# Layer-1 weight scaling and the edge-window validity test moved from the vector engine to GpSimd

A Trainium2 kernel in raw Bass, reviewed for correctness before it was run.

## The reference

~~~python
import numpy as np
import jax
import jax.numpy as jnp
def _softmax(x, axis=-1):
    return jax.nn.softmax(x, axis=axis)
def _gelu(x):
    return jax.nn.gelu(x, approximate=True)
def _silu(x):
    return jax.nn.silu(x)
def _sigmoid(x):
    return jax.nn.sigmoid(x)
def _layernorm(x, axis=-1, eps=1e-05):
    m = jnp.mean(x, axis=axis, keepdims=True)
    v = jnp.var(x, axis=axis, keepdims=True)
    return (x - m) / jnp.sqrt(v + eps)
def _scatter_add(tgt, idx, src, axis=0):
    return tgt.at[idx].add(src)
def _segment_sum(src, seg, n):
    return jax.ops.segment_sum(src, seg, n)
kernel_name = 'mk_gnn_resnorm_d1_gnn_r16_6e1e0a'
def setup_inputs(seed: int=0):
    np.random.seed(seed)
    _w = jnp.asarray
    def _rec_inputs():
        import jax
        import jax.numpy as jnp
        _gk = jax.random.key(seed)
        x = -0.0008691 + 1 * jax.random.normal(jax.random.fold_in(_gk, 1), (3125, 128), jnp.float32)
        _s = jax.random.randint(jax.random.fold_in(_gk, 2), (50000,), 0, 3125, jnp.int32)
        _d = jax.random.randint(jax.random.fold_in(_gk, 3), (50000,), 0, 3125, jnp.int32)
        _loop = jnp.arange(3125, dtype=jnp.int32)
        src = jnp.concatenate([_s, _d, _loop])
        dst = jnp.concatenate([_d, _s, _loop])
        _o = jnp.argsort(dst, stable=True)
        src = src[_o]
        dst = dst[_o]
        return (x, src, dst)
    x, src, dst = _rec_inputs()
    def _L0_gnn_setup():
        import jax, jax.numpy as jnp
        import numpy as np
        N = 625
        E = 10000
        IN = 128
        H1, C1 = (4, 128)
        H2, C2 = (2, 128)
        def transformer_conv(x, src, dst, Wq, bq, Wk, bk, Wv, bv, Ws, bs, H, C, concat):
            n = x.shape[0]
            q = (x @ Wq + bq).reshape(n, H, C)
            k = (x @ Wk + bk).reshape(n, H, C)
            v = (x @ Wv + bv).reshape(n, H, C)
            alpha = jnp.einsum('ehc,ehc->eh', q[dst], k[src]) / jnp.sqrt(jnp.float32(C))
            amax = jax.ops.segment_max(alpha, dst, num_segments=n)
            amax = jax.lax.stop_gradient(jnp.where(jnp.isfinite(amax), amax, 0.0))
            p = jnp.exp(alpha - amax[dst])
            denom = jax.ops.segment_sum(p, dst, num_segments=n) + 1e-16
            out = jax.ops.segment_sum(p[:, :, None] * v[src], dst, num_segments=n)
            out = out / denom[:, :, None]
            out = out.reshape(n, H * C) if concat else out.mean(axis=1)
            return out + x @ Ws + bs
        key = jax.random.key(seed)
        ks = jax.random.split(key, 20)
        w = lambda k, s: jax.random.normal(k, s, jnp.float32) * 0.02
        inp = {'x': jax.random.normal(ks[0], (N, IN), jnp.float32), 'edge_index': jax.random.randint(ks[1], (2, E), 0, N, jnp.int32), 'Wq1': w(ks[2], (IN, H1 * C1)), 'bq1': w(ks[3], (H1 * C1,)), 'Wk1': w(ks[4], (IN, H1 * C1)), 'bk1': w(ks[5], (H1 * C1,)), 'Wv1': w(ks[6], (IN, H1 * C1)), 'bv1': w(ks[7], (H1 * C1,)), 'Ws1': w(ks[8], (IN, H1 * C1)), 'bs1': w(ks[9], (H1 * C1,)), 'Wq2': w(ks[10], (H1 * C1, H2 * C2)), 'bq2': w(ks[11], (H2 * C2,)), 'Wk2': w(ks[12], (H1 * C1, H2 * C2)), 'bk2': w(ks[13], (H2 * C2,)), 'Wv2': w(ks[14], (H1 * C1, H2 * C2)), 'bv2': w(ks[15], (H2 * C2,)), 'Ws2': w(ks[16], (H1 * C1, C2)), 'bs2': w(ks[17], (C2,))}
        return inp
    _L0_gnn_all = _L0_gnn_setup()
    _L0_gnn_in = {k: v for k, v in _L0_gnn_all.items() if k in ('Wq1', 'bq1', 'Wk1', 'bk1', 'Wv1', 'bv1', 'Ws1', 'bs1', 'Wq2', 'bq2', 'Wk2', 'bk2', 'Wv2', 'bv2', 'Ws2', 'bs2')}
    del _L0_gnn_all
    return {'x': x, 'src': src, 'dst': dst, 'L0_gnn_Wq1': _L0_gnn_in['Wq1'], 'L0_gnn_bq1': _L0_gnn_in['bq1'], 'L0_gnn_Wk1': _L0_gnn_in['Wk1'], 'L0_gnn_bk1': _L0_gnn_in['bk1'], 'L0_gnn_Wv1': _L0_gnn_in['Wv1'], 'L0_gnn_bv1': _L0_gnn_in['bv1'], 'L0_gnn_Ws1': _L0_gnn_in['Ws1'], 'L0_gnn_bs1': _L0_gnn_in['bs1'], 'L0_gnn_Wq2': _L0_gnn_in['Wq2'], 'L0_gnn_bq2': _L0_gnn_in['bq2'], 'L0_gnn_Wk2': _L0_gnn_in['Wk2'], 'L0_gnn_bk2': _L0_gnn_in['bk2'], 'L0_gnn_Wv2': _L0_gnn_in['Wv2'], 'L0_gnn_bv2': _L0_gnn_in['bv2'], 'L0_gnn_Ws2': _L0_gnn_in['Ws2'], 'L0_gnn_bs2': _L0_gnn_in['bs2']}
def reference(x, src, dst, L0_gnn_Wq1, L0_gnn_bq1, L0_gnn_Wk1, L0_gnn_bk1, L0_gnn_Wv1, L0_gnn_bv1, L0_gnn_Ws1, L0_gnn_bs1, L0_gnn_Wq2, L0_gnn_bq2, L0_gnn_Wk2, L0_gnn_bk2, L0_gnn_Wv2, L0_gnn_bv2, L0_gnn_Ws2, L0_gnn_bs2):
    import jax
    import jax.numpy as jnp
    def _L0_gnn_ref(x, edge_index, Wq1, bq1, Wk1, bk1, Wv1, bv1, Ws1, bs1, Wq2, bq2, Wk2, bk2, Wv2, bv2, Ws2, bs2):
        import jax, jax.numpy as jnp
        import numpy as np
        N = 625
        E = 10000
        IN = 128
        H1, C1 = (4, 128)
        H2, C2 = (2, 128)
        def transformer_conv(x, src, dst, Wq, bq, Wk, bk, Wv, bv, Ws, bs, H, C, concat):
            n = x.shape[0]
            q = (x @ Wq + bq).reshape(n, H, C)
            k = (x @ Wk + bk).reshape(n, H, C)
            v = (x @ Wv + bv).reshape(n, H, C)
            alpha = jnp.einsum('ehc,ehc->eh', q[dst], k[src]) / jnp.sqrt(jnp.float32(C))
            amax = jax.ops.segment_max(alpha, dst, num_segments=n)
            amax = jax.lax.stop_gradient(jnp.where(jnp.isfinite(amax), amax, 0.0))
            p = jnp.exp(alpha - amax[dst])
            denom = jax.ops.segment_sum(p, dst, num_segments=n) + 1e-16
            out = jax.ops.segment_sum(p[:, :, None] * v[src], dst, num_segments=n)
            out = out / denom[:, :, None]
            out = out.reshape(n, H * C) if concat else out.mean(axis=1)
            return out + x @ Ws + bs
        src, dst = (edge_index[0], edge_index[1])
        h = transformer_conv(x, src, dst, Wq1, bq1, Wk1, bk1, Wv1, bv1, Ws1, bs1, H1, C1, True)
        h = jax.nn.relu(h)
        out = transformer_conv(h, src, dst, Wq2, bq2, Wk2, bk2, Wv2, bv2, Ws2, bs2, H2, C2, False)
        return out
    edge_index = jnp.stack([src, dst])
    x = _layernorm(x + _L0_gnn_ref(x, edge_index, L0_gnn_Wq1, L0_gnn_bq1, L0_gnn_Wk1, L0_gnn_bk1, L0_gnn_Wv1, L0_gnn_bv1, L0_gnn_Ws1, L0_gnn_bs1, L0_gnn_Wq2, L0_gnn_bq2, L0_gnn_Wk2, L0_gnn_bk2, L0_gnn_Wv2, L0_gnn_bv2, L0_gnn_Ws2, L0_gnn_bs2), axis=-1)
    return x
_drawn_inputs = setup_inputs
def setup_inputs(seed=0):
    import zlib
    import numpy as np
    out = dict(_drawn_inputs(seed))
    spreads = {}
    factors = {'L0_gnn_Wq1': 8.0,
     'L0_gnn_bq1': 8.0,
     'L0_gnn_Wk1': 8.0,
     'L0_gnn_bk1': 64.0,
     'L0_gnn_Wv1': 4.489,
     'L0_gnn_bv1': 7.583,
     'L0_gnn_bs1': 8.0,
     'L0_gnn_Wq2': 8.0,
     'L0_gnn_bq2': 40.597,
     'L0_gnn_Wk2': 8.0,
     'L0_gnn_bk2': 64.0,
     'L0_gnn_bv2': 4.539,
     'L0_gnn_bs2': 2.871}
    for name, (base, spread) in spreads.items():
        noise = np.random.default_rng([zlib.crc32(name.encode()), seed]).standard_normal(out[name].shape)
        drawn = base * np.exp(spread * noise) if base else spread * noise
        out[name] = jnp.asarray(drawn.astype(out[name].dtype))
    for name, factor in factors.items():
        out[name] = (out[name] * factor).astype(out[name].dtype)
    return out
~~~

## The kernel before

This version passed the check below.

Parts that the change does not touch are left out, as marked.

~~~python
import math
from contextlib import ExitStack
import concourse.bass as bass
import concourse.mybir as mybir
F32 = mybir.dt.float32
F16 = mybir.dt.float16
BF16 = mybir.dt.bfloat16
I32 = mybir.dt.int32
ALU = mybir.AluOpType
ACT = mybir.ActivationFunctionType
AX = mybir.AxisListType
N = 3125
TP = 125
NT = N // TP
C = 128
H1, H2 = 4, 2
E = 103125
CE = 125
NCH = E // CE
CG = 11
CP = NCH // CG
PT = 4
PW = PT * TP
PIECES = [(a, min(a + PW, N)) for a in range(0, N, PW)]
NP = len(PIECES)
JW = 4 * C
JPIECES = [(a, min(a + JW, N)) for a in range(0, N, JW)]
FB = 16
CUTS = ((0, 512), (512, 1024), (1024, 1536), (1536, 2048), (2048, 2432), (2432, 2816), (2816, N))
HALVES = ((0, 1), (2, 3))
ND = 4
NQ = len(CUTS) - ND
EXP_PARTS = ((0, 1), (2, 3), (4, 5, 6))
LEAD = 5
NORM_GROUPS = ((0, 12), (12, 23), (23, NT))
STORES_AT = {(14, 0): ((0, 6),), (14, 1): ((6, 12),), (24, 1): ((12, 18),), (NT, 0): ((18, 23), (23, NT))}
NORMS_AT = {(13, h, k): (6 * h + k - 1,) for h in range(2) for k in range(1, 7)}
NORMS_AT.update({(24, h, k): tuple(range(12 + 6 * h + k - 1, min(23, 12 + 6 * h + k))) for h in range(2) for k in range(1, 7)})
ROW_SPLIT = ((0, 112), (112, TP))
WD = 6
CB = 150
CA = -(-N // CB)
ROWS = WD * CA
WB = 6
KW = 2
PAIR = 2
BIG = 1.5 * 2.0 ** 23
NBAT = -(-N // (WD * WB))
WG = 5
NWP = WG * C
SLOTS = KW * C
PER_BANK = 512 // CB
BANKS_PER = WB // PER_BANK
PAIRS = 2
LARGEST_AFTER, LISTS_AFTER, BOUNDS_AT, SCALE_AFTER, ROOT_AT, KV_FROM, CHECK_AFTER = 1, 5, 4, 7, 8, 15, 17
LISTS_AT = (9, 10, 12, 13)
HOTS = 3
LOGS = 4
UNIT_BANKS = 3
SOON = 4
LOG_SPLIT = ((0, 112), (112, ROWS))
SLOW = 3
MID = 1600.0
FAR = 300.0
STEEP = 2.0 ** 100
NO_COUNT = 2.0 ** -60
SCALE = float(C) ** -0.5
TINY = 1e-30
NO_EDGE = 1e28
P_UP = 2.0 ** 14
LOG_P_UP = math.log(P_UP)
V_UP = 2.0 ** 12
EXPONENT = 0x7F800000
INVERSE = 254 << 23
EPS_DENOM = 1e-16
EPS_NORM = 1e-5
def wait(eng, sem, value):
    if not (isinstance(value, int) and value <= 0):
        eng.wait_ge(sem, value)
def blocks_in(cut):
    return range(cut[0] // C, -(-cut[1] // C))
def width_of(b):
    return min(C, N - b * C)
def build(nc, x, src, dst, Wq1, bq1, Wk1, bk1, Wv1, bv1, Ws1, bs1,
          Wq2, bq2, Wk2, bk2, Wv2, bv2, Ws2, bs2, out):
    mask_dram = nc.dram_tensor("mask_scratch", (NBAT * WB * WD, CA * CB), F32, kind="Internal").ap()
    hT_dram = nc.dram_tensor("hT_scratch", (C, H1, N), F32, kind="Internal").ap()
    with ExitStack() as ctx:
        def sb(name, shape, dt=F32):
            return ctx.enter_context(nc.sbuf_tensor(name, shape, dt))
        ident = sb("ident", [C, C])
        s_seen = ctx.enter_context(nc.semaphore("wait_seen"))
        h_max = sb("h_max", [C, H1, NT, 1])
        with ExitStack() as lay:
            def sb1(name, shape, dt=F32):
                return lay.enter_context(nc.sbuf_tensor(name, shape, dt))
# ... lines 97 to 111 left out
        with ExitStack() as lay:
            def sb2(name, shape, dt=F32):
                return lay.enter_context(nc.sbuf_tensor(name, shape, dt))
# ... lines 115 to 127 left out
class Scales:
    def __init__(self, nc, sb, sem, layer, H, KC, W, v_row, bias_cols, v_back, abs_w, up, bank, ident):
        self.nc, self.H, self.KC, self.W = nc, H, KC, W
        self.v_row, self.cols = v_row, bias_cols
        self.v_back, self.abs_w, self.bank, self.ident = v_back, abs_w, bank, ident
        self.top = sb(f"feature_max{layer}", [C, KC])
        self.top_b = sb(f"feature_max_b{layer}", [C, KC, C])
        self.abs_rows = sb(f"bias_rows{layer}", [C, 3, H * C])
        self.up = up
        names = ("abs_weights", "feature_bounds", "bounds_summed", "ratio", "root", "scales", "scale_columns", "scaled")
        (self.s_abs, self.s_top, self.s_bound, self.s_ratio, self.s_root, self.s_up, self.s_colp, self.s_scaled) = (
            sem(f"{n}_ready{layer}") for n in names)
    def magnitudes(self, act):
        for i in range(3):
            act.activation(self.abs_w[:, i, :, :], self.W[i][:, :, :], ACT.Abs).then_inc(self.s_abs, 1)
            act.activation(self.abs_rows[:, i, :], self.v_row[:, :] if i == 2 else self.abs_rows[:, i, :], ACT.Abs).then_inc(self.s_abs, 1)
    def root(self, act):
        act.wait_ge(self.s_ratio, 1)
        act.activation(self.up[:, 0, :], self.up[:, 0, :], ACT.Sqrt).then_inc(self.s_root, 1)
    def bounds(self, pe):
        pe.wait_ge(self.s_abs, 6)
        pe.wait_ge(self.s_top, 1)
        for i in range(3):
            for k in range(self.KC):
                last = pe.matmul(self.bank[i][:, 0:self.H * C], self.top_b[:, k, :], self.abs_w[:, i, k, :],
                                 start=k == 0, stop=k == self.KC - 1)
            last.then_inc(self.s_bound, 1)
    def columns(self, pe):
        pe.wait_ge(self.s_up, 1)
        for i in range(2):
            for h in range(self.H):
                n = i * self.H + h
                last = pe.matmul(self.bank[4][:, n:n + 1], self.up[0:1, i, h * C:(h + 1) * C], self.ident[0:1, 0:1],
                                 start=True, stop=True)
        last.then_inc(self.s_colp, 1)
    def largest(self, dve, link, features):
        link(dve.tensor_reduce(self.top[:, :], features, AX.XY, ALU.max, apply_absolute_value=True))
        dve.tensor_copy(self.top_b[:, :, :], self.top[:, :].unsqueeze(2).broadcast_to([C, self.KC, C])
                        ).then_inc(self.s_top, 1)
    def power(self, dve, link, to, of):
        link(dve.tensor_scalar(to.bitcast(I32), of.bitcast(I32), EXPONENT, None, ALU.bitwise_and))
    def inverse(self, dve, link, to, of, sem=None):
        link(dve.tensor_scalar(to.bitcast(I32), of.bitcast(I32), -1, INVERSE, ALU.mult, ALU.add), sem)
    def scale(self, dve, link):
        self.scale_bounds(dve, link)
        self.scale_weights(dve, link)
        self.scale_columns(dve, link)
    def scale_bounds(self, dve, link):
        up, bound, H = self.up, self.abs_rows, self.H
        for i in range(3):
            dve.wait_ge(self.s_bound, i + 1)
            ins = dve.scalar_tensor_tensor(bound[:, i, :], self.bank[i][:, 0:H * C], TINY, bound[:, i, :], ALU.max, ALU.add)
        link(ins)
        self.power(dve, link, up[:, 0, :], bound[:, 0, :])
        self.inverse(dve, link, up[:, 0, :], up[:, 0, :])
        dve.tensor_tensor(up[:, 0, :], bound[:, 1, :], up[:, 0, :], ALU.mult).then_inc(self.s_ratio, 1)
        self.power(dve, link, self.v_back[:, :], bound[:, 2, :])
        self.inverse(dve, link, up[:, 2, :], self.v_back[:, :])
        dve.tensor_scalar(self.v_back[:, :], self.v_back[:, :], 1.0 / (V_UP * P_UP), None, ALU.mult)
        link(dve.tensor_scalar(up[:, 2, :], up[:, 2, :], V_UP, None, ALU.mult))
    def scale_weights(self, dve, link):
        up, H = self.up, self.H
        dve.wait_ge(self.s_root, 1)
        self.power(dve, link, up[:, 0, :], up[:, 0, :])
        self.inverse(dve, link, up[:, 1, :], up[:, 0, :], self.s_up)
        for i in (0, 2, 1):
            w = self.W[i]
            factor = up[:, i, :].unsqueeze(1).broadcast_to([C, self.KC, H * C])
            dve.tensor_tensor(w[:, :, :], w[:, :, :], factor, ALU.mult).then_inc(self.s_scaled, 1)
        dve.tensor_tensor(self.v_row[:, :], self.v_row[:, :], up[:, 2, :], ALU.mult).then_inc(self.s_scaled, 1)
    def scale_columns(self, dve, link):
        H = self.H
        dve.wait_ge(self.s_colp, 1)
        for i in range(2):
            b = self.cols[i]
            dve.tensor_tensor(b[:, :], b[:, :], self.bank[4][:, i * H:(i + 1) * H], ALU.mult).then_inc(self.s_scaled, 1)
        self.wait_scaled(dve)
    def wait_weights(self, eng):
        eng.wait_ge(self.s_scaled, 2)
    def wait_rows(self, eng):
        eng.wait_ge(self.s_scaled, 4)
    def wait_scaled(self, eng):
        eng.wait_ge(self.s_scaled, 6)
def mask_and_projections(nc, x, src, dst, Wk, bk, Wv, bv, Wq, bq, Ws, bs,
                         ident, L, mask_dram):
    xT, KT, V = L["featT"], L["KT"], L["V"]
    with ExitStack() as ctx:
        def sb(name, shape, dt=F32):
            return ctx.enter_context(nc.sbuf_tensor(name, shape, dt))
        def sem(name):
            return ctx.enter_context(nc.semaphore(name))
        Wk_sb, Wv_sb = sb("Wk1_sb", [C, 1, H1 * C]), sb("Wv1_sb", [C, 1, H1 * C])
        bk_sb, bv_sb = sb("bk1_sb", [C, H1]), sb("bv1_sb", [C, H1 * C])
        abs_w = sb("abs_w1", [C, 3, 1, H1 * C])
        k_room = L["K_room"][:, :].bitcast(F32)
        xres = k_room[0:TP, 0:NT * C].rearrange("p (t c) -> p t c", c=C)
        up_at = (H1 - 1) * N
        up = k_room[:, up_at:up_at + 3 * H1 * C].rearrange("c (i n) -> c i n", i=3)
        minus = sb("minus_ident", [C, C], F16)
        hot = sb("hot", [C, HOTS, PAIR * WB * KW * (ROWS + CB)], BF16)
        rel = sb("rel", [C, 2, NWP * KW, 2], F16)
        row_iota, col_iota = sb("row_iota", [C, ROWS], F16), sb("col_iota", [C, CB], F16)
        log = sb("log", [ROWS, LOGS, WB * CB])
        zeros = sb("zeros", [1, 512], BF16)
        pick = sb("pick", [96, C], BF16)
# ... lines 233 to 235 left out
        bias_high = [k_room[0:96, bias_at + (2 + i) * 256:bias_at + (3 + i) * 256].bitcast(BF16) for i in range(2, 4)]
        tiny = sb("tiny", [ROWS, 1])
        last_i, last = sb("last_i", [CP, CG], I32), sb("last", [CP, CG])
        first_dst = sb("first_dst", [CP, NWP], F16)
# ... lines 240 to 248 left out
        got = [late(10, 3, I32)[:, 0:WG * SLOTS], late(13, 3, I32)[:, 0:WG * SLOTS]]
        digit = late(16, 3, F32)[:, 0:WG * SLOTS]
        row_v, col_v = late(19, 3, F32)[:, 0:WG * SLOTS], late(22, 3, F32)[:, 0:WG * SLOTS]
        probe = late(7, 2, I32)[:, 0:WG * CE]
        lower = late(0, 2, F32)[:, 0:WG * CE]
        valid = late(3, 3, F32)[:, 0:WG * SLOTS]
        ends_i = hot[0:CP, 1, 0:4 * CG * CE].bitcast(I32).rearrange("p (a n) -> p a n", a=2)
        ends_f = ends_i.bitcast(F32)
        high = hot[0:CP, 2, 0:2 * CG * CE].bitcast(F32)
        listed = rel[:, :, :, :].rearrange("e a n b -> e (a n b)").bitcast(F32)
        row_of, col_of = listed[0:CE, 0:NCH], listed[0:CE, NCH:2 * NCH]
        batch_iota = abs_w[0:CE, 0, 0, 0:WB * ROWS // 2].bitcast(F16)
        base = abs_w[0:CE, 1, 0, 0:NBAT]
        hot_flat = hot[0:CE, :, :].rearrange("e r n -> e (r n)")
        SH = WB * ROWS + CB
        slow_rows = [hot_flat[:, i * SH:i * SH + WB * ROWS] for i in range(2 * SLOW)]
        slow_cols = [hot_flat[:, i * SH + WB * ROWS:(i + 1) * SH] for i in range(2 * SLOW)]
        banks = ctx.enter_context(nc.psum_tensor("mask_banks", [C, 8, 512], F32))
        bank = [banks[:, i, :] for i in range(8)]
# ... lines 268 to 275 left out
        s_got = [[sem(f"window_{end}{n}_loaded") for n in range(WG)] for end in ("dst", "src")]
        s_list, s_lp = sem("edge_values_ready"), sem("edge_values_in_psum")
        s_rel = [sem("row_values_ready"), sem("column_values_ready")]
        s_in, s_inp, s_many = sem("inside_ready"), sem("inside_in_psum"), sem("many_ready")
        s_hot, s_cnt, s_log = sem("hot_ready"), sem("count_in_psum"), sem("logarithm_ready")
        s_stored = [sem(f"mask_stored{i}") for i in range(LOGS)]
        s_pad = sem("value_pad_cleared")
        s_part, s_parts = sem("bias_part_chain"), sem("bias_parts_ready")
        s_up, s_hi = sem("unit_in_psum"), sem("unit_hi_ready")
        s_lowp, s_lo = sem("unit_low_in_psum"), sem("unit_low_ready")
        s_rows = sem("bias_rows_loaded")
        s_ends, s_ends_list, s_ep, s_e = (sem(n) for n in ("edge_lists_loaded", "edge_lists_converted", "ends_in_psum", "ends_ready"))
        s_ghot, s_gfree, s_gcnt, s_glog, s_gstored = (sem(n) for n in (
            "general_hot_ready", "general_hot_free", "general_count_in_psum", "general_log_free", "general_mask_stored"))
        scales = Scales(nc, sb, sem, 1, H1, 1, (Wk_sb, L["Wq"], Wv_sb), bv_sb,
                        (bk_sb, L["bq"]), L["v_back"], abs_w, up, [bank[5], bank[6], bank[7], None, bank[6]], ident)
        XG = 4
        x_groups = [range(a, min(a + XG, NT)) for a in range(0, NT, XG)]
        EG = 6
        e_groups = [(w, g, min(g + EG, CG)) for w in range(2) for g in range(0, CG, EG)]
        EB, LIST_BANKS, CHUNK_BANK = (5, 6), (7, 4), 4
        LOG_STORED = 16 * len(LOG_SPLIT)
        HALF = PAIR * WB * KW * ROWS
        CONSTS = 9
        KU = H1 * NP
        UNITS = KU + NT
# ... lines 302 to 323 left out
        LAST_AT = NBAT - 2
# ... lines 325 to 334 left out
        with nc.Block() as block:
            @block.sync
            def _(sp):
# ... lines 338 to 347 left out
                for i, b in enumerate((bk, bq)):
                    sp.dma_start(scales.abs_rows[:, i, :], b.partition_broadcast(C)).then_inc(s_rows, 16)
                sp.dma_start(bv_sb[:, :], bv.partition_broadcast(C)).then_inc(s_rows, 16)
                with nc.allow_non_contiguous_dma("small bias columns"):
# ... lines 352 to 365 left out
            def _(act):
# ... lines 367 to 374 left out
                def unit(m, part):
                    psum, *to = unit_parts(m)
                    act.wait_ge((s_up, s_lowp)[part], m + 1)
                    kind, t = order[m]
                    if kind == "V" and part == 0:
# ... lines 380 to 394 left out
                act.wait_ge(s_rows, 48)
                scales.magnitudes(act)
                act.wait_ge(s_const, 5)
                for b in range(NBAT):
                    if b in LISTS_AT:
                        column_values(LISTS_AT.index(b) + 1)
                    if b == ROOT_AT:
                        scales.root(act)
                    if b == KV_FROM:
                        scales.wait_scaled(act)
                    logarithm(b)
                    if b in unit_of:
                        unit(unit_of[b], 0)
                    if low_of(b) is not None:
                        unit(low_of(b), 1)
                act.wait_ge(s_late, 32)
# ... lines 411 to 432 left out
            def _(pool):
# ... lines 434 to 443 left out
                pool.memset(tiny[:, :], NO_COUNT).then_inc(s_const, 1)
                pool.iota(row_iota[:, :], [[1, ROWS]], base=0, channel_multiplier=0,
                          allow_small_or_imprecise_dtypes=True).then_inc(s_const, 1)
                pool.iota(col_iota[:, :], [[1, CB]], base=0, channel_multiplier=0,
                          allow_small_or_imprecise_dtypes=True).then_inc(s_const, 1)
                pool.wait_ge(s_chunk, 1)
                def load_probe(n):
                    pool.indirect_dma_start(probe[:, n * CE:(n + 1) * CE], None, dst.rearrange("(c e) -> c e", e=CE),
                                            bass.IndirectOffsetOnAxis(ap=chunk_i[:, n:n + 1], axis=0)).then_inc(s_probe[n], 16)
                def load_slots(n):
                    for which, ends in enumerate((dst, src)):
                        pool.indirect_dma_start(got[which][:, n * SLOTS:(n + 1) * SLOTS], None,
                                                ends.rearrange("(e one) -> e one", one=1),
                                                bass.IndirectOffsetOnAxis(ap=start_i[:, n:n + 1], axis=0)
                                                ).then_inc(s_got[which][n], 16)
                load_probe(0)
                pool.wait_ge(s_chunk, 2)
                load_probe(1)
                pool.wait_ge(s_start, 1)
                load_slots(0)
                for n in range(2, WG):
                    load_probe(n)
                pool.wait_ge(s_start, 2)
                for n in range(1, WG):
                    load_slots(n)
                pool.wait_ge(s_ident, 1)
                pool.tensor_scalar(minus[:, :], ident[:, :], -1.0, None, ALU.mult).then_inc(s_minus, 1)
                pool.wait_ge(scales.s_bound, 3)
                pool.iota(batch_iota, [[1, WB * ROWS]], base=0, channel_multiplier=0,
                          allow_small_or_imprecise_dtypes=True).then_inc(s_const, 1)
                pool.iota(base, [[-WB * ROWS, NBAT]], base=0, channel_multiplier=0,
                          allow_small_or_imprecise_dtypes=True).then_inc(s_const, 1)
                pool.memset(pick[:, :], 0.0).then_inc(s_part, 1)
                pool.wait_ge(s_part, 1)
                for i in range(3):
                    pool.memset(pick[32 * i:32 * i + 1, :], 1.0).then_inc(s_parts, 1)
                scales.wait_rows(pool)
                pool.wait_ge(s_parts, 3)
                bias = bv_sb[0:96, :]
                pool.tensor_copy(bias_high[0], bias).then_inc(s_part, 1)
                pool.wait_ge(s_part, 2)
                pool.tensor_copy(bias_parts[0:32, :], bias_high[0][0:32, :]).then_inc(s_parts, 1)
                pool.tensor_tensor(bias_left, bias, bias_high[0], ALU.subtract).then_inc(s_part, 1)
                pool.wait_ge(s_part, 3)
                pool.tensor_copy(bias_high[1], bias_left).then_inc(s_part, 1)
                pool.wait_ge(s_part, 4)
                pool.tensor_copy(bias_parts[32:64, :], bias_high[1][32:64, :]).then_inc(s_parts, 1)
                pool.tensor_tensor(bias_parts[64:96, :], bias_left[64:96, :], bias_high[1][64:96, :], ALU.subtract).then_inc(s_parts, 1)
            @block.vector
            def _(dve):
                chain = [0]
                def link(ins, sem=None):
                    chain[0] += sem is None
                    ins.then_inc(sem or s_dve, 1)
                    dve.wait_ge(sem or s_dve, chain[0] if sem is None else 1)
                dve.memset(zeros[:, :], 0.0).then_inc(s_log, PAIRS)
                dve.memset(many[:, :], 0).then_inc(s_glog, PAIRS)
                dve.wait_ge(s_last, 16)
                link(dve.tensor_scalar(last[:, :], last_i[:, :], -MID, None, ALU.add))
                dve.wait_ge(s_const, 3)
                def chunks_below(w0, w1, g0, g1):
                    for g in range(g0, g1):
                        dve.tensor_scalar(below[:, g, w0 * C:w1 * C], first_dst[:, w0 * C:w1 * C], last[:, g:g + 1], None,
                                          ALU.is_gt).then_inc(s_below, 1)
                def first_chunks(w0, w1):
                    dve.wait_ge(s_chunkp, w1)
                    link(dve.tensor_scalar(chunk_f[:, w0:w1], chunks_psum(w0)[:, w0:w1], float(NCH - 1), None, ALU.min))
                    dve.tensor_copy(chunk_i[:, w0:w1], chunk_f[:, w0:w1]).then_inc(s_chunk, 1)
                chunks_below(0, 1, 0, CG)
                chunks_below(1, WG, 0, SOON)
                first_chunks(0, 1)
                chunks_below(1, WG, SOON, CG)
                first_chunks(1, WG)
                def first_slots(g0, g1):
                    for n in range(g0, g1):
                        dve.wait_ge(s_probe[n], 16)
                    G = g1 - g0
                    e0, e1 = g0 * CE, g1 * CE
                    link(dve.tensor_tensor(lower[:, e0:e1].rearrange("p (n e) -> p n e", n=G),
                                           probe[:, e0:e1].rearrange("p (n e) -> p n e", n=G),
                                           window_dst[:, g0:g1].unsqueeze(2).broadcast_to([C, G, CE]), ALU.is_lt))
                    link(dve.tensor_reduce(skip[:, g0:g1], lower[:, e0:e1].rearrange("p (n e) -> p n e", n=G), AX.X, ALU.add))
                    link(dve.scalar_tensor_tensor(skip[:, g0:g1], chunk_f[:, g0:g1], float(CE), skip[:, g0:g1], ALU.mult, ALU.add))
                    dve.tensor_scalar(start_i[:, g0:g1], skip[:, g0:g1], float(E - SLOTS), None, ALU.min).then_inc(s_start, 1)
                def slot_values(g0, g1):
                    for n in range(g0, g1):
                        for which in range(2):
                            dve.wait_ge(s_got[which][n], 16)
                    G = g1 - g0
                    a, b = g0 * SLOTS, g1 * SLOTS
                    link(dve.tensor_scalar(digit[:, a:b], got[1][:, a:b], 1.0 / CB, 0.5 / CB - 0.5, ALU.mult, ALU.add))
                    link(dve.tensor_scalar(digit[:, a:b], digit[:, a:b], BIG, BIG, ALU.add, ALU.subtract))
                    row3, dst3 = (v[:, a:b].rearrange("p (n e) -> p n e", n=G) for v in (row_v, got[0]))
                    link(dve.tensor_tensor(row3, dst3, window_dst[:, g0:g1].unsqueeze(2).broadcast_to([C, G, SLOTS]), ALU.subtract))
                    dve.scalar_tensor_tensor(row_v[:, a:b], row_v[:, a:b], float(CA), digit[:, a:b], ALU.mult, ALU.add).then_inc(s_list, 1)
                    dve.scalar_tensor_tensor(col_v[:, a:b], digit[:, a:b], -float(CB), got[1][:, a:b], ALU.mult, ALU.add).then_inc(s_list, 1)
                def row_values(n):
                    dve.wait_ge(s_lp, n + 1)
                    dve.tensor_scalar(window_values(0, n), psum_values(0), -FAR, FAR, ALU.max, ALU.min).then_inc(s_rel[0], 1)
                def hots(d):
# ... lines 544 to 547 left out
                    n = len(windows) * KW
                    for kind, (iota, width) in enumerate(((row_iota, ROWS), (col_iota, CB))):
                        values = rel[:, kind, windows[0] * KW:windows[0] * KW + n, :]
                        dve.tensor_tensor(
                            hot[:, d % HOTS, kind * HALF:kind * HALF + n * width].rearrange("e (n m two) -> e n m two", n=n, two=2),
                            iota[:, :].rearrange("e (m two) -> e m two", two=2).unsqueeze(1).broadcast_to([C, n, width // 2, 2]),
                            values.unsqueeze(2).broadcast_to([C, n, width // 2, 2]), ALU.is_equal).then_inc(s_hot, 1)
                first_slots(0, 1)
                slot_values(0, 1)
                row_values(0)
                dve.wait_ge(s_const, 7)
                for b in range(NBAT):
                    if b % PAIR == 0:
                        hots(b // PAIR)
                    if b == 0:
                        first_slots(1, WG)
                    if b == LARGEST_AFTER:
                        dve.wait_ge(s_xt, len(x_groups))
                        scales.largest(dve, link, xT[:, :, :].rearrange("c k (t n) -> c k t n", n=TP))
                    if b == LISTS_AFTER:
                        slot_values(1, WG)
                    if b - 1 in LISTS_AT:
                        row_values(LISTS_AT.index(b - 1) + 1)
                    if b == SCALE_AFTER:
                        dve.wait_ge(s_bias, 32)
                        scales.scale_bounds(dve, link)
                    if b == ROOT_AT + 1:
                        scales.scale_weights(dve, link)
                    if b == ROOT_AT + 5:
                        scales.scale_columns(dve, link)
                    if b == CHECK_AFTER:
                        link(dve.tensor_scalar(valid, row_v, float(ROWS), None, ALU.is_lt))
                        link(dve.scalar_tensor_tensor(valid, row_v, 0.0, valid, ALU.is_ge, ALU.mult))
                        dve.tensor_reduce(inside[:, :], valid, AX.X, ALU.add).then_inc(s_in, 1)
                    if b == CHECK_AFTER + 4:
                        dve.wait_ge(s_inp, 1)
                        dve.tensor_scalar(many[:, :], bank[CHUNK_BANK][0:1, 511:512], float(E), None, ALU.is_lt).then_inc(s_many, 1)
                        dve.memset(V[:, NT - 1, :, :, :], 0.0).then_inc(s_pad, 1)
                def ends_on_partitions(which):
                    for n, (of, g0, g1) in enumerate(e_groups):
                        if of == which:
                            dve.wait_ge(s_ep, n + 1)
                            to = (row_of, col_of)[which].rearrange("e (p g) -> e g p", g=CG)[:, g0:g1, :]
                            dve.tensor_copy(to, bank[EB[n % 2]][0:CE, 0:(g1 - g0) * CP].rearrange("e (g p) -> e g p", p=CP)
                                            ).then_inc(s_e, 1)
                dve.wait_ge(s_many, 1)
                is_many = dve.value_load(many[0:1, 0:1], min_val=0, max_val=1)
                with dve.If(is_many > 0):
                    dve.wait_ge(s_ends, 32)
                    dve.wait_ge(s_cnt, NBAT)
                    dve.wait_ge(s_const, CONSTS)
                    link(dve.tensor_scalar(high, ends_i[:, 1, :], 1.0 / CB, 0.5 / CB - 0.5, ALU.mult, ALU.add))
                    link(dve.tensor_scalar(high, high, BIG, BIG, ALU.add, ALU.subtract))
                    dve.scalar_tensor_tensor(ends_f[:, 0, :], ends_i[:, 0, :], float(CA), high, ALU.mult, ALU.add
                                             ).then_inc(s_ends_list, 1)
                    dve.scalar_tensor_tensor(ends_f[:, 1, :], high, -float(CB), ends_i[:, 1, :], ALU.mult, ALU.add
                                             ).then_inc(s_ends_list, 1)
                    for which in range(2):
                        ends_on_partitions(which)
                    dve.wait_ge(s_e, len(e_groups))
                    def general_hots(b, c, u):
                        for i in range(SLOW):
# ... lines 610 to 612 left out
                            ins = dve.tensor_scalar(slow_cols[u * SLOW + i], col_iota[0:CE, :], col_of[:, bass.ds(chunk, 1)],
                                                    None, ALU.is_equal)
                        ins.then_inc(s_ghot, 1)
                    with dve.Fori(0, NBAT) as b:
# ... lines 617 to 623 left out
            def _(pe):
# ... lines 625 to 631 left out
                def list_transposes(n):
                    pe.wait_ge(s_list, 2 if n == 0 else 4)
                    for i in range(2):
                        wait(pe, s_rel[i], n)
                    if n > 0:
                        pe.wait_ge(scales.s_ratio, 1)
                    for i, values in enumerate((row_v, col_v)):
                        for k in range(KW):
                            ins = pe.transpose(bank[LIST_BANKS[i]][:, k * C:(k + 1) * C],
                                               values[:, n * SLOTS + k * C:n * SLOTS + (k + 1) * C], ident[:, :])
                    ins.then_inc(s_lp, 1)
                def unit(m):
# ... lines 644 to 650 left out
                    else:
# ... lines 652 to 655 left out
                        ins = pe.matmul(psum[0:r, :], pick[:, 0:r], bias_parts[:, :], start=False, stop=True,
                                        skip_group_check=True)
                    ins.then_inc(s_up, 1)
                def unit_low(m):
                    psum, hi, _ = unit_parts(m)
# ... lines 661 to 674 left out
                for b in range(NBAT):
# ... lines 676 to 695 left out
                    if b == KV_FROM:
                        scales.wait_weights(pe)
                        for kind in range(2):
                            pe.wait_ge(s_rel[kind], WG)
# ... lines 700 to 706 left out
                with pe.If(is_many > 0):
# ... lines 708 to 717 left out
                    def general_batch(b, u):
# ... lines 719 to 721 left out
                        CS = NCH // SLOW
# ... lines 723 to 742 left out
def projections2(nc, x, bs2, xres, Wk, bk, Wv, bv, Wq, bq, Ws, L, hT_dram, h_max, ident):
    hT, KT, V = L["featT"], L["KT"], L["V"]
    with ExitStack() as ctx:
        def sb(name, shape, dt=F32):
            return ctx.enter_context(nc.sbuf_tensor(name, shape, dt))
        def sem(name):
            return ctx.enter_context(nc.semaphore(name))
# ... lines 750 to 754 left out
        bank = [ctx.enter_context(nc.psum_tensor(f"proj_bank{i}", [C, 512], F32)) for i in range(5)]
# ... lines 756 to 765 left out
        with nc.Block() as block:
            @block.sync
            def _(sp):
# ... lines 769 to 771 left out
                for i, b in enumerate((bk, bq)):
                    sp.dma_start(scales.abs_rows[:, i, :], b.partition_broadcast(C)).then_inc(s_rows, 16)
                sp.dma_start(bv_sb[:, :], bv.partition_broadcast(C)).then_inc(s_rows, 16)
                for p, (a, b) in enumerate(JPIECES):
# ... lines 776 to 780 left out
            def _(act):
# ... lines 782 to 788 left out
                scales.root(act)
                scales.wait_scaled(act)
                for n in range(H2 * NP):
                    h, (a, b) = n % H2, JPIECES[n // H2]
# ... lines 793 to 808 left out
            def _(dve):
                chain = [0]
                def link(ins, sem=None):
                    chain[0] += sem is None
                    ins.then_inc(sem or s_dve, 1)
                    dve.wait_ge(sem or s_dve, chain[0] if sem is None else 1)
                link(dve.memset(V[:, NT - 1, :, :, :], 0.0))
                scales.largest(dve, link, h_max[:, :, :, :])
# ... lines 817 to 840 left out
            def _(pe):
                scales.bounds(pe)
                scales.columns(pe)
                scales.wait_weights(pe)
                n = 0
                for p, (a, b) in enumerate(JPIECES):
# ... lines 847 to 861 left out
def attention(nc, layer, H, KC, L, mask_dram, ident, s_seen, done=(), hT_dram=None, h_max=None, xres=None, y=None, stats=None, out=None):
    featT, KT, V, v_back, Wq, Ws, bq = (L[n] for n in ("featT", "KT", "V", "v_back", "Wq", "Ws", "bq"))
    W = H * C if layer == 1 else C
    with ExitStack() as ctx:
        def sb(name, shape, dt=F32):
            return ctx.enter_context(nc.sbuf_tensor(f"{name}_l{layer}", shape, dt))
        def bank(name):
            return ctx.enter_context(nc.psum_tensor(f"{name}_l{layer}", [C, 512], F32))
        def sem(name):
            return ctx.enter_context(nc.semaphore(f"{name}_l{layer}"))
        q_now = sb("q_now", [C, 2, TP])
        QT = sb("QT", [C, 2, 2, C], F16)
# ... lines 874 to 890 left out
        S = [bank(f"score{i}") for i in range(3)]
        T = [bank(f"transposed{i}") for i in range(2)]
# ... lines 893 to 914 left out
        EP = len(EXP_PARTS)
        FIRST = ((0, CUTS[1][1]), (CUTS[1][1], N))
        s_first = [sem("mask_first_a"), sem("mask_first_b")]
        PART_PIECES = ((0, 1), (2, 3), (4, 5), (6,)) if layer == 1 else ((0, 1, 2, 3), (4, 5, 6))
        MASK_PARTS = [(CUTS[pieces[0]][0], CUTS[pieces[-1]][1]) for pieces in PART_PIECES]
        CLEAR_AT = ({(0, 2): 0, (0, 5): 1, (1, 2): 2, (1, 5): 3, (2, 1): 4, (2, 4): 5, (2, 6): 6} if layer == 1 else
                    {(1, 1): 0, (1, 3): 1, (1, 4): 2, (1, 6): 3, (0, 1): 4, (0, 3): 5, (0, 5): 6})
        CLEAR_AHEAD = {p: 2 if layer == 2 and p in PART_PIECES[0] else 1 for p in range(NP)}
# ... lines 923 to 945 left out
        with nc.Block() as block:
# ... lines 947 to 1007 left out
            def _(pool):
# ... lines 1009 to 1022 left out
                def finish(t, h):
                    s = t * H + h
                    o = summed[:, h % 2, :]
                    pool.wait_ge(s_sum, s + 1)
                    pool.tensor_tensor(o, o, v_back[0:TP, h * C:(h + 1) * C], ALU.mult).then_inc(s_back, 1)
                    pool.wait_ge(s_w2, s + 1)
                    pool.wait_ge(s_back, s + 1).then_inc(s_seen, 1)
                    pool.tensor_scalar(o, o, weight[:, h % 2:h % 2 + 1], None, ALU.mult).then_inc(s_wtd, 1)
                    pool.wait_ge(s_skip, t + 1)
                    pool.wait_ge(s_wtd, s + 1)
# ... lines 1033 to 1130 left out
            def _(dve):
                def clear_mask(t, p):
# ... lines 1133 to 1138 left out
                    piece = mask[:, t % 2, a:b]
                    dve.scalar_tensor_tensor(piece, piece, STEEP, piece, ALU.mult, ALU.min).then_inc(s_cleared, 1)
                def masked_scores(s, h, p, parity):
                    a, b = CUTS[p]
# ... lines 1143 to 1152 left out
                    if p == NP - 1:
# ... lines 1154 to 1156 left out
                        wait(dve, s_w2, s - 1)
                        dve.tensor_scalar(neg_max[:, h % 2:h % 2 + 1], neg_top[:, :], LOG_P_UP, None, ALU.add).then_inc(s_max, 1)
                def low_part(s, h, q):
                    n = len(blocks_in(CUTS[ND + q]))
# ... lines 1161 to 1163 left out
                def weights(s, h, k):
# ... lines 1165 to 1167 left out
                    if k == 2:
                        dve.wait_ge(s_steps, 3 * s + 1)
                        dve.tensor_scalar(denom[:, :], all_total[:, :], (1.0 if layer == 1 else float(H2)) / P_UP,
                                          EPS_DENOM, ALU.mult, ALU.add).then_inc(s_steps, 1)
                    if k == 3:
                        dve.wait_ge(s_steps, 3 * s + 2)
                        dve.reciprocal(inv[:, :], denom[:, :]).then_inc(s_steps, 1)
                    if k == 4:
                        dve.wait_ge(s_steps, 3 * s + 3)
                        wait(dve, s_wtd, s - 1)
                        dve.tensor_scalar(weight[:, h % 2:h % 2 + 1], neg_max[:, h % 2:h % 2 + 1], NO_EDGE, inv[:, 0:1],
                                          ALU.is_lt, ALU.mult).then_inc(s_w2, 1)
                def value_sum(s, h):
                    dve.wait_ge(s_fv, ND * (s + 1))
# ... lines 1182 to 1200 left out
                def normed_rows(t):
                    g = next(n for n, (a, b) in enumerate(NORM_GROUPS) if a <= t < b)
                    dve.wait_ge(s_inv, g + 1)
                    dve.tensor_scalar(y[:, t, :], y[:, t, :], moments[:, t, 0:1], dev[:, t:t + 1],
                                      ALU.subtract, ALU.mult).then_inc(s_normed, 1)
                def tile(t, i, parity):
                    for h in range(H):
# ... lines 1208 to 1358 left out
_INS = ["x", "src", "dst"] + ["L0_gnn_" + a + b + n for n in "12" for a, b in
                              (("W", "q"), ("b", "q"), ("W", "k"), ("b", "k"), ("W", "v"), ("b", "v"), ("W", "s"), ("b", "s"))]
def kernel(**inputs):
# ... lines 1362 to 1367 left out
    for name in _INS:
        a = _np.ascontiguousarray(inputs[name])
        arrays[f"in_{name}"] = a
        args.append(nc.dram_tensor(f"in_{name}", a.shape, _mybir.dt.from_np(a.dtype), kind="ExternalInput").ap())
    args.append(nc.dram_tensor("out", (N, C), F32, kind="ExternalOutput").ap())
# ... lines 1373 to 1376 left out
~~~

## The change

The vector engine is the busy engine while the layer-1 mask is built, so work that does not have to run there moves to GpSimd. The four in-place multiplications of the weights and the value-bias row become `multiply_weights(eng)`. Layer 1 issues it from GpSimd once the scales are ready, while layer 2 still issues it from the vector engine. GpSimd also computes the 0/1 `valid` array, reusing `digit` as scratch, which leaves the vector engine only the final reduction.

~~~diff
--- before.py
+++ after.py
@@ -170,8 +170,9 @@
         link(dve.tensor_scalar(to.bitcast(I32), of.bitcast(I32), -1, INVERSE, ALU.mult, ALU.add), sem)
     def scale(self, dve, link):
         self.scale_bounds(dve, link)
         self.scale_weights(dve, link)
+        self.multiply_weights(dve)
         self.scale_columns(dve, link)
     def scale_bounds(self, dve, link):
         up, bound, H = self.up, self.abs_rows, self.H
         for i in range(3):
@@ -189,13 +190,16 @@
         up, H = self.up, self.H
         dve.wait_ge(self.s_root, 1)
         self.power(dve, link, up[:, 0, :], up[:, 0, :])
         self.inverse(dve, link, up[:, 1, :], up[:, 0, :], self.s_up)
+    def multiply_weights(self, eng):
+        up, H = self.up, self.H
+        eng.wait_ge(self.s_up, 1)
         for i in (0, 2, 1):
             w = self.W[i]
             factor = up[:, i, :].unsqueeze(1).broadcast_to([C, self.KC, H * C])
-            dve.tensor_tensor(w[:, :, :], w[:, :, :], factor, ALU.mult).then_inc(self.s_scaled, 1)
-        dve.tensor_tensor(self.v_row[:, :], self.v_row[:, :], up[:, 2, :], ALU.mult).then_inc(self.s_scaled, 1)
+            eng.tensor_tensor(w[:, :, :], w[:, :, :], factor, ALU.mult).then_inc(self.s_scaled, 1)
+        eng.tensor_tensor(self.v_row[:, :], self.v_row[:, :], up[:, 2, :], ALU.mult).then_inc(self.s_scaled, 1)
     def scale_columns(self, dve, link):
         H = self.H
         dve.wait_ge(self.s_colp, 1)
         for i in range(2):
@@ -476,8 +480,9 @@
                 pool.memset(pick[:, :], 0.0).then_inc(s_part, 1)
                 pool.wait_ge(s_part, 1)
                 for i in range(3):
                     pool.memset(pick[32 * i:32 * i + 1, :], 1.0).then_inc(s_parts, 1)
+                scales.multiply_weights(pool)
                 scales.wait_rows(pool)
                 pool.wait_ge(s_parts, 3)
                 bias = bv_sb[0:96, :]
                 pool.tensor_copy(bias_high[0], bias).then_inc(s_part, 1)
@@ -488,8 +493,13 @@
                 pool.tensor_copy(bias_high[1], bias_left).then_inc(s_part, 1)
                 pool.wait_ge(s_part, 4)
                 pool.tensor_copy(bias_parts[32:64, :], bias_high[1][32:64, :]).then_inc(s_parts, 1)
                 pool.tensor_tensor(bias_parts[64:96, :], bias_left[64:96, :], bias_high[1][64:96, :], ALU.subtract).then_inc(s_parts, 1)
+                pool.wait_ge(s_list, 4)
+                pool.tensor_scalar(valid, row_v, float(ROWS), None, ALU.is_lt).then_inc(s_part, 1)
+                pool.tensor_scalar(digit, row_v, 0.0, None, ALU.is_ge).then_inc(s_part, 1)
+                pool.wait_ge(s_part, 6)
+                pool.tensor_tensor(valid, valid, digit, ALU.mult).then_inc(s_part, 1)
             @block.vector
             def _(dve):
                 chain = [0]
                 def link(ins, sem=None):
@@ -575,10 +585,9 @@
                         scales.scale_weights(dve, link)
                     if b == ROOT_AT + 5:
                         scales.scale_columns(dve, link)
                     if b == CHECK_AFTER:
-                        link(dve.tensor_scalar(valid, row_v, float(ROWS), None, ALU.is_lt))
-                        link(dve.scalar_tensor_tensor(valid, row_v, 0.0, valid, ALU.is_ge, ALU.mult))
+                        dve.wait_ge(s_part, 7)
                         dve.tensor_reduce(inside[:, :], valid, AX.X, ALU.add).then_inc(s_in, 1)
                     if b == CHECK_AFTER + 4:
                         dve.wait_ge(s_inp, 1)
                         dve.tensor_scalar(many[:, :], bank[CHUNK_BANK][0:1, 511:512], float(E), None, ALU.is_lt).then_inc(s_many, 1)
~~~

## The check

The check is the build for the chip, then a run in the instruction-level simulator with its race detector on. The run must end, and the outputs must be finite and agree with the reference within bounds. The ways it can end:

A. it passes
B. a data race: two accesses to the same memory (SBUF, PSUM or DRAM) that nothing orders, a PSUM bank conflict among them
C. a semaphore race: a wait that different increments can meet, or an increment or clear that is not ordered with a wait and can change what the wait sees
D. deadlock or hang: instructions wait on each other for ever, whether the build finds the cycle, the simulator stops, or the run times out
E. NaN or inf turns up in an output or on the way
F. wrong values: finite, but they differ from the reference by more than the check allows
G. a read of memory that was never written or still holds another tile's data, or an access out of bounds
H. the build refuses the kernel: no space, an operand or instruction that the hardware rules do not allow, or a check of the builder such as low-precision accumulation
I. the chip stops the program with an error

## The review, before the run

**Operands of the moved multiplications.** GpSimd has waited for `s_bound` 3, which follows `s_abs` 6. The loads and ScalarE's absolute-value reads of the weights and `v_row` are therefore finished. `eng.wait_ge(self.s_up, 1)` follows the vector engine's `inverse`, which runs after linked writes of `up[:, 0, :]` and `up[:, 2, :]`. All three factor rows are ready. Shapes are [128, 1, 512] for the weights and [128, 512] for `v_row`, fp32 on both sides, in SBUF only. Safe.

**Layer 2.** `scale` calls `multiply_weights(dve)` after `scale_weights`. The second wait on `s_up` is already met, and one engine still makes all six increments. Safe.

**`s_scaled` in layer 1.** Before, the vector engine made all six increments in one order: W0, W2, W1, `v_row`, then two bias columns. A count of 2 or 4 therefore named particular writes. Now GpSimd makes four, and the vector engine makes two in `scale_columns`. Each wait in turn:
- `wait_scaled` (6), on ScalarE and at the end of `scale_columns`, needs every increment. Safe, and it also covers GpSimd's reads of `up` before K is written over that room.
- `wait_weights` (2) on PE at b = 15 no longer names W0 and W2 by its count. However, the batch-14 counts need `hots(7)`. The vector engine issues that after its own wait for 6 at b = 13, so PE should be ordered indirectly.
- `wait_rows` (4) on GpSimd comes directly after its own four multiplications. `columns` on PE needs only `s_up`, and `scale_columns` needs only `s_colp`. The two column increments are not ordered against GpSimd's multiplications or this wait. Four can be GpSimd's 4, or 2 from GpSimd plus 2 from the vector engine.

In the mixed case the wait opens before `eng.tensor_tensor(self.v_row[:, :], ...)` has completed. The next instruction, `pool.tensor_copy(bias_high[0], bias)`, reads `bv_sb`, the same memory. The kernel puts a semaphore between such same-engine pairs elsewhere, for example `pool.wait_ge(s_part, 2)`. Timing favours the intended order, with columns at b = 13 and `s_up` at b = 9, but no dependency enforces it. None of the vector work shown between those points waits for GpSimd. This wait deserves the least trust.

**`s_part`.** GpSimd alone increments it: `pick` 1, `bias_high[0]` 2, `bias_left` 3, `bias_high[1]` 4, `valid` 5, `digit` 6, product 7. `pool.wait_ge(s_part, 6)` covers both inputs of the product, and `dve.wait_ge(s_part, 7)` covers the product before the reduction. Safe.

**`row_v`, `digit`, `valid`.** `s_list` reaches 4 only after both `slot_values` calls. Its last increment is the `col_v` instruction, the last reader of `digit`. Overwriting `digit` is therefore ordered, and `row_v` is complete. The vector engine has by then waited for `s_chunkp`, so earlier users of that scratch are likewise past. `s_in` now follows GpSimd's accesses through the wait for 7. The omitted V evacuation has to wait for it before reusing the `digit` tiles, which leaves a small residual risk.

**Deadlock.** GpSimd needs `s_up` (b = 9) and `s_list` 4 (b = 5). The vector engine needs GpSimd at b = 13 and b = 17. No cycle.

**Numerics and legality.** The fp32 products are the same. `valid` is still the product of two 0/1 tests, with the same bounds. No GpSimd operand is in PSUM, and no new memory is allocated.

The one open fault is the count on `s_scaled`: two unordered engines feed a semaphore that has a partial-count wait.

Chances: A 19%, B 8%, C 66%, D 2%, E 1%, F 1%, G 1%, H 2%, I 0%.

Forecast: C.

## The result

The version failed with a data race.

~~~text
RaceCondition: Serialization hazard (Pool instruction with Q7 core 0 writing SBUF partitions 32-47 then Pool instruction with Q7 core 2 writing SBUF partitions 32-47): the earlier instruction is Pool instruction #35 and engine Pool is only synchronized with Pool instructions through #33 when the current instruction issues; two Q7 cores both reading, or both writing, the same 16 SBUF partitions at the same time can corrupt data and hang the Pool engine (seen on trn2 hardware). Make the Pool engine wait for the earlier instruction's completion before it issues the current one.
Earlier instruction:
I-1030 :  PL Memset out=[dt.bfloat16@pick_set+4096:[[128, 1], [1, 128]]] mode=Const constant=16256  update:S[bias_parts_ready]++1
Current instruction:
I-1033 :  PL TensorTensor wait:S[scales_ready1]>=1 out=[dt.float32@Wk1_sb_set:[[512, 128], [1, 512]]] in=[dt.float32@Wk1_sb_set:[[512, 128], [1, 512]], dt.float32@KT1_set+9375:[[12500, 128], [1, 512]]] op=AluOpType.mult  update:S[scaled_ready1]++1
~~~

## The repair

A later version passed the same check. Against the failing version:

~~~diff
--- before.py
+++ after.py
@@ -196,18 +196,19 @@
         eng.wait_ge(self.s_up, 1)
         for i in (0, 2, 1):
             w = self.W[i]
             factor = up[:, i, :].unsqueeze(1).broadcast_to([C, self.KC, H * C])
             eng.tensor_tensor(w[:, :, :], w[:, :, :], factor, ALU.mult).then_inc(self.s_scaled, 1)
         eng.tensor_tensor(self.v_row[:, :], self.v_row[:, :], up[:, 2, :], ALU.mult).then_inc(self.s_scaled, 1)
     def scale_columns(self, dve, link):
         H = self.H
         dve.wait_ge(self.s_colp, 1)
+        self.wait_rows(dve)
         for i in range(2):
             b = self.cols[i]
             dve.tensor_tensor(b[:, :], b[:, :], self.bank[4][:, i * H:(i + 1) * H], ALU.mult).then_inc(self.s_scaled, 1)
         self.wait_scaled(dve)
     def wait_weights(self, eng):
         eng.wait_ge(self.s_scaled, 2)
     def wait_rows(self, eng):
         eng.wait_ge(self.s_scaled, 4)
     def wait_scaled(self, eng):
@@ -475,31 +476,33 @@
                 pool.wait_ge(scales.s_bound, 3)
                 pool.iota(batch_iota, [[1, WB * ROWS]], base=0, channel_multiplier=0,
                           allow_small_or_imprecise_dtypes=True).then_inc(s_const, 1)
                 pool.iota(base, [[-WB * ROWS, NBAT]], base=0, channel_multiplier=0,
                           allow_small_or_imprecise_dtypes=True).then_inc(s_const, 1)
                 pool.memset(pick[:, :], 0.0).then_inc(s_part, 1)
                 pool.wait_ge(s_part, 1)
                 for i in range(3):
                     pool.memset(pick[32 * i:32 * i + 1, :], 1.0).then_inc(s_parts, 1)
+                pool.wait_ge(s_parts, 3)
                 scales.multiply_weights(pool)
                 scales.wait_rows(pool)
                 pool.wait_ge(s_parts, 3)
                 bias = bv_sb[0:96, :]
                 pool.tensor_copy(bias_high[0], bias).then_inc(s_part, 1)
                 pool.wait_ge(s_part, 2)
                 pool.tensor_copy(bias_parts[0:32, :], bias_high[0][0:32, :]).then_inc(s_parts, 1)
                 pool.tensor_tensor(bias_left, bias, bias_high[0], ALU.subtract).then_inc(s_part, 1)
                 pool.wait_ge(s_part, 3)
                 pool.tensor_copy(bias_high[1], bias_left).then_inc(s_part, 1)
                 pool.wait_ge(s_part, 4)
                 pool.tensor_copy(bias_parts[32:64, :], bias_high[1][32:64, :]).then_inc(s_parts, 1)
                 pool.tensor_tensor(bias_parts[64:96, :], bias_left[64:96, :], bias_high[1][64:96, :], ALU.subtract).then_inc(s_parts, 1)
+                pool.wait_ge(s_parts, 6)
                 pool.wait_ge(s_list, 4)
                 pool.tensor_scalar(valid, row_v, float(ROWS), None, ALU.is_lt).then_inc(s_part, 1)
                 pool.tensor_scalar(digit, row_v, 0.0, None, ALU.is_ge).then_inc(s_part, 1)
                 pool.wait_ge(s_part, 6)
                 pool.tensor_tensor(valid, valid, digit, ALU.mult).then_inc(s_part, 1)
             @block.vector
             def _(dve):
                 chain = [0]
                 def link(ins, sem=None):
~~~

## Which parts matter

Each of these was run through the same check:

- only the part of the repair at lines 205 to 205 (from `for i in range(2):`) of the failing version: failed with a data race, as before
- only the part of the repair at lines 484 to 484 (from `scales.multiply_weights(pool)`) of the failing version: failed with a data race ("RaceCondition: Serialization hazard (Pool instruction with Q7 core 0 reading SBUF partitions 32-47 then Pool instruction with Q7 core 2 reading SBUF partitions 32-47): the earlier instruction is Pool instruction #45 and engine Pool is only synchronized with Pool instructions through #44 when the current instruction issues; two Q7 cores both reading, or both writing, the same 16 SBUF partitions at the same time can corrupt data and hang the Pool engine (seen on trn2 hardware). Make the Pool engine wait for the earlier instruction's completion before it is")
- only the part of the repair at lines 497 to 497 (from `pool.wait_ge(s_list, 4)`) of the failing version: failed with a data race, as before
- the repair without its part at lines 205 to 205 (from `for i in range(2):`) of the failing version: failed with a semaphore race ("SemaphoreRace: DVE (I-1209) increments semaphore 170:scaled_ready1 from 4 to 5 and is not ordered after Pool (I-1039)'s wait for it >= 4, which can be met by Pool (I-1034) (incremented it to 1), Pool (I-1035) (incremented it to 2), Pool (I-1036) (incremented it to 3), Pool (I-1037) (incremented it to 4) and also by Pool (I-1034) (incremented it to 1), Pool (I-1035) (incremented it to 2), Pool (I-1036) (incremented it to 3) and this update: on hardware the wait may pass after either.")
- the repair without its part at lines 484 to 484 (from `scales.multiply_weights(pool)`) of the failing version: failed with a data race, as before
- the repair without its part at lines 497 to 497 (from `pool.wait_ge(s_list, 4)`) of the failing version: failed with a data race ("RaceCondition: Serialization hazard (Pool instruction with Q7 core 0 reading SBUF partitions 32-47 then Pool instruction with Q7 core 2 reading SBUF partitions 32-47): the earlier instruction is Pool instruction #45 and engine Pool is only synchronized with Pool instructions through #44 when the current instruction issues; two Q7 cores both reading, or both writing, the same 16 SBUF partitions at the same time can corrupt data and hang the Pool engine (seen on trn2 hardware). Make the Pool engine wait for the earlier instruction's completion before it is")

## Why

**The fault.** The change put `scales.multiply_weights(pool)` directly after these GpSimd lines:

- `pool.memset(pick[32 * i:32 * i + 1, :], 1.0).then_inc(s_parts, 1)`

In the version before, the next GpSimd instruction after these memsets that touches SBUF, `pool.tensor_copy(bias_high[0], bias)`, came behind `pool.wait_ge(s_parts, 3)`. Now four 128-partition multiplications come ahead of that wait.

**How the message arises.** `pick` has 128 columns, so the offset 4096 in `pick_set+4096` is row 32: I-1030 is the memset at i = 1. The message attributes this one-row instruction at partition 32 to Q7 core 0. The first multiplication, on `Wk1_sb`, covers 128 partitions, so core 2 serves partitions 32-47.

The two instructions touch different tensors but the same 16 partitions, through different cores. The only wait between them is `eng.wait_ge(self.s_up, 1)`. `s_up` is raised by the vector engine, and nothing makes that depend on the memset.

Taking I-1030 as #35, the memset of all 96 rows of `pick` is #33. `pool.wait_ge(s_part, 1)` covers it, which matches "only synchronized with Pool instructions through #33".

**A second instance.** The run with only the wait before `multiply_weights` fails at #45, synchronized through #44. Counting on:

- #36 is the last row memset.
- #37 to #40 are the multiplications.
- #41 to #44 end with the copy into `bias_high[1]`, covered by `pool.wait_ge(s_part, 4)`.
- #45 is the copy of `bias_parts[32:64, :]`, which the message has core 0 reading at partitions 32-47.

The next full-width GpSimd instruction is the new `pool.tensor_scalar(valid, row_v, ...)`. `pool.wait_ge(s_list, 4)` does not order it after #45. That message is cut before it names the instructions, so the names rest on this count. In the version before, nothing follows the `bias_parts` instructions on GpSimd within this block.

**A third fault, separate.** GpSimd and the vector engine both raise `s_scaled`, while GpSimd waits for 4. Without `self.wait_rows(dve)` the repaired version fails with a SemaphoreRace: four GpSimd increments, or three plus one from the vector engine, can meet that wait. The reported data race comes up first and hides this fault.

**What the repair does.**

- `pool.wait_ge(s_parts, 3)` before `multiply_weights` waits for the three row memsets to complete. It removes the reported hazard.
- `pool.wait_ge(s_parts, 6)` waits for those three plus the three `bias_parts` writes. It removes the hazard at #45, and by the same reasoning any with #46 at partitions 64-95.
- `self.wait_rows(dve)` holds the vector engine's two increments until GpSimd has made its four, so a count of 4 again means the four multiplications. It has nothing to do with the reported message.

All three are cures: each waits for the completion of the very instructions concerned. The runs show that each is needed. Leaving out any one fails, with the reported race, the #45 race or the SemaphoreRace respectively, and none of the three passes alone.

The old `pool.wait_ge(s_parts, 3)` after `wait_rows` is now redundant by its count; removing it is not run. Layer 2's `multiply_weights(dve)` and the `s_part` counts 5 to 7 play no part.

**Not settled.** The runs do not show how often the overlap would really occur, since `s_up` may come long after the memsets have finished.

## On a chip

It could: the tool message says that two Q7 cores both reading or both writing the same 16 partitions can corrupt data and hang the Pool engine, and that this was seen on trn2 hardware. The Trainium skill's GPSIMD Engine Reference supports the premise that consecutive Pool instructions are no barrier between the cores, but it describes only stale reads after another core's write. It gives core k the partitions 16k to 16k+15, so that an instruction starting at partition 32 puts core 0 there rests on the tool message. No chip run of this kernel is shown, and waiting for `s_up` may hide the first overlap most of the time.

## The review in hindsight

The review chose C and gave B 8%. Its `s_scaled` finding is real: the repair without `wait_rows(dve)` fails with that SemaphoreRace, at three GpSimd increments plus one, where the review spoke of two plus two. It is not what fails first.

The step that went wrong is "Operands of the moved multiplications", which checked the accesses to `up`, the weights and `v_row`, and the shapes, and closed with "Safe." It did not consider that two GpSimd instructions may need ordering though they share no bytes. The `s_part` paragraph is right about its counts but leaves the same gap before the `valid` work.

Given the rule in the tool message, the start partitions on GpSimd would have shown it: `pick[32 * i:32 * i + 1, :]`, then full-width multiplications, with no wait on `s_parts` between them. Later come `bias_parts[32:64, :]` and `bias_parts[64:96, :]`, then full-width `valid`.

The earlier code also held a clue. `pool.wait_ge(s_parts, 3)` stood before `pool.tensor_copy(bias_high[0], bias)`, which does not touch `pick`. A wait with no shared bytes behind it may order something else, and the change inserted work ahead of it.

The Trainium skill's GPSIMD Engine Reference says that consecutive Pool instructions are not a barrier between cores, which was a reason to look at GpSimd instructions with no wait between them. Its mapping of core k to partitions 16k to 16k+15 does not by itself put two cores on the same partitions; that comes from the tool message.

## What to carry to other kernels

When work is moved onto GpSimd, list the GpSimd instructions around it, not only the adjacent ones, with their start partitions and partition counts. By the tool message, two that start at different partitions and overlap in partitions can reach the same 16 partitions through different Q7 cores, so check for a wait on the earlier one's completion even if they share no bytes. A wait that seems to protect no data may be doing this, so do not insert work ahead of it. If the move gives a semaphore a second incrementing engine, recheck every wait for a partial count.
